# A change to a kernel

A Trainium2 kernel in raw Bass. Each change is traced through the code before it is run; then its result is given, and at the end why.

## The inputs

From the reference program:

~~~python
kernel_name = 'mk_macaron_d2_jaxref_r8_a8c8f8'
~~~

The reference program's inputs, by name, type and shape:

~~~text
L0_attn_x: float32 [1, 2048, 128]
L0_attn_Wq: float32 [128, 128]
L0_attn_Wk: float32 [128, 128]
L0_attn_Wv: float32 [128, 128]
L0_attn_Wo: float32 [128, 128]
L0_ffn_Wr: float32 [8, 128]
L0_ffn_We: float32 [8, 128, 128]
L1_attn_Wq: float32 [128, 128]
L1_attn_bq: float32 [128]
L1_attn_Wk: float32 [128, 128]
L1_attn_bk: float32 [128]
L1_attn_Wv: float32 [128, 128]
L1_attn_bv: float32 [128]
L1_attn_Wo: float32 [128, 128]
L1_attn_bo: float32 [128]
L1_ffn_Wr: float32 [128, 8]
L1_ffn_br: float32 [8]
L1_ffn_W1: float32 [8, 128, 512]
L1_ffn_b1: float32 [8, 512]
L1_ffn_W2: float32 [8, 512, 128]
L1_ffn_b2: float32 [8, 128]
~~~

## The kernel

This version passes the check below. Parts that the changes do not touch are left out, as marked.

~~~python
from contextlib import ExitStack
import concourse.bass as bass
from concourse import mybir
F32 = mybir.dt.float32
BF16 = mybir.dt.bfloat16
I32 = mybir.dt.int32
U32 = mybir.dt.uint32
ALU = mybir.AluOpType
ACT = mybir.ActivationFunctionType
AX = mybir.AxisListType
P = 128
D = 128
N = 2048
T = N // P
BANK = 512
NC = N // BANK
TC = BANK // P
EPS = 1e-5
E = 8
CAP = int(N * 2 / E * 1.5) + 1
BIG = 3.0e38
LA_EPS = 1e-6
H = 16
HD = D // H
HID = 512
HC = HID // P
ROW = D + 1
TOKENS_KEPT = 8
W1_COLS = HID + HC
NT = N // P + E
SCALE = float(HD) ** -0.5
LAYERS = ["top2", "linear", "top2", "top1", "softmax", "top1"]
GH = 4
UNITS = (H // GH) * NC
TERMS = 9
KROWS = TERMS * HD
KFULL = KROWS + 2
PAD_FROM = KROWS // 32 * 32
KEY_TILES = N // P
STEPS = KEY_TILES * GH
RING = 8
SLOTS = GH * TC * 2
AHEAD = 8
def macaron(nc, x_in, wq0, wk0, wv0, wo0, wr0, we0, wq1, bq1, wk1, bk1, wv1, bv1, wo1, bo1,
            wr1, br1, w11, b11, w21, b21, out):
    with ExitStack() as ctx:
        def sb(name, shape, dt=F32):
            return ctx.enter_context(nc.sbuf_tensor(name, shape, dt))
        def sem(name):
            return ctx.enter_context(nc.semaphore(name))
        X = sb("X", [P, N])
        XN = sb("XN", [P, N])
        XT = sb("XT", [P, N])
        WQKV0 = sb("WQKV0", [P, 3 * D])
        WO0 = sb("WO0", [P, D])
        WR0 = sb("WR0", [P, E])
        WE0 = sb("WE0", [P, E * D])
        WQKV1 = sb("WQKV1", [P, 3 * D])
        WO1 = sb("WO1", [P, D])
        QKV_BIAS = sb("QKV_BIAS", [P, 3])
        BO1 = sb("BO1", [P, D])
        WR1 = sb("WR1", [P, E])
        BR1 = sb("BR1", [P, E])
        W1 = sb("W1", [P, E * W1_COLS])
        W2 = sb("W2", [P, E * HC * D])
        ident = sb("ident", [P, P])
        upper = sb("upper", [P, P], BF16)
        ones = sb("ones", [P, P], BF16)
        desc = sb("desc", [P, T * E])
        block_diag = sb("block_diag", [P, D])
        steps128 = sb("steps128", [P, E * T])
        tile_no = sb("tile_no", [P, NT * E])
        ones8 = sb("ones8", [P, E])
        row_no = sb("row_no", [P, T + NT])
        stats = sb("stats", [P, T * 6])
        small = sb("small", [P, 12 * T])
        route = sb("route", [P, 7 * T * E])
        mask = sb("mask", [P, (T + 1) * E], BF16)
        gate = sb("gate", [P, T * E])
        dest = sb("dest", [P, T], U32)
        slot_token = sb("slot_token", [P, TOKENS_KEPT], U32)
        tile_expert = sb("tile_expert", [P, NT], I32)
        plan = sb("plan", [P, 8 * E])
        plan_big = sb("plan_big", [P, NT * E])
        arena = sb("arena", [P, 16384])
        probs = sb("probs", [P, RING * BANK])
        osb = sb("osb", [P, UNITS * BANK])
        VCUR = sb("VCUR", [P, 2 * KEY_TILES * GH * 32])
        blank_rows = osb[:, 0:NT * ROW].rearrange("p (j r) -> p j r", r=ROW)
        VALL = XN
        psum = ctx.enter_context(nc.psum_tensor("psum", [P, 8 * BANK], F32))
        def bank(b, n=1):
            return psum[:, b * BANK:(b + n) * BANK]
        sorted_in = {k: nc.dram_tensor(f"sorted_in{k}", [NT * P, ROW], F32, kind="Internal").ap()
                     for k, kind in enumerate(LAYERS) if kind == "top1"}
        y_dram = nc.dram_tensor("y_rows", [N + NT * P, D], F32, kind="Internal").ap()
        q_dram = nc.dram_tensor("q_parts", [H, 3, HD, N], BF16, kind="Internal").ap()
        k_dram = nc.dram_tensor("k_parts", [3, D, N], BF16, kind="Internal").ap()
        def col(i, n=T):
            return small[:, i * T:i * T + n]
        def te(i):
            return route[:, i * T * E:(i + 1) * T * E].rearrange("p (t e) -> p t e", e=E)
        def over_experts(ap, m=T):
            return ap.unsqueeze(2).broadcast_to([P, m, E])
        x_loaded = [sem(f"x_loaded{c}") for c in range(NC)]
        consts_done = sem("consts_done")
        w_router = sem("w_router")
        w_top2 = sem("w_top2")
        w_linear = sem("w_linear")
        w_top1 = sem("w_top1")
        w_softmax = sem("w_softmax")
        blank_rows_ready = sem("blank_rows_ready")
        zero_rows_done = sem("zero_rows_done")
        out_stored = sem("out_stored")
        y_in = [sem(f"y_in{c}") for c in range(NC)]
        CONSTS = 24
        stats_done, moments, var_ready, std_ready, normed, turned, xt_ready = (
            sem(n) for n in ("stats_done", "moments", "var_ready", "std_ready", "normed", "turned", "xt_ready"))
        offset_ready, normed_too = sem("offset_ready"), sem("normed_too")
        MOMENTS = 7
        def wait_normed(eng, s, tiles):
            eng.wait_ge(normed, s["k"] * (T // 2) + min(tiles, T // 2))
            if tiles > T // 2:
                eng.wait_ge(normed_too, s["k"] * (T // 2) + tiles - T // 2)
        def layer_sems(k, kind):
            names = []
            if kind in ("top2", "top1"):
                names += ["logits_ready", "routing", "mask_ready", "ranks_ready", "gate_ready"]
            if kind == "top2":
                names += ["gap_ready", "gap_exp", "y_ready", "weighted", "added", "added_too"]
            if kind == "linear":
                names += ["q_raw", "q_neg", "q_exp", "q_done", "kv_raw", "k_neg", "k_exp", "k_done",
                          "v_done", "kv_sum", "kv_blocks", "num_ready", "den_free", "norm_chain",
                          "o_ready", "o_turned", "ot_ready", "out_ready", "added"]
            if kind == "top1":
                names += ["rows_scattered", "bias_in", "t1_done", "xs_ready", "tokens_ready", "numbers_in", "w1_ready", "b2_ready", "h_done",
                          "bias_done", "gelu_done", "y_done", "y_ready", "added"]
                names += [f"xs_in{u}" for u in range(4)] + [f"ys_out{u}" for u in range(4)]
            if kind == "softmax":
                names += ["proj_raw", "part1", "rest1", "part2", "part3", "parts_out",
                          "first_head_in0", "first_head_in1", "first_head_in2", "first_head_in3", "v_raw", "v_all", "pads_done", "group_in", "v_cur", "o_bank_free", "max_raw",
                          "max_read", "max_ready", "max_turned", "shift_split", "shift_in", "exp_loaded", "score_ready",
                          "exp_done", "pv_done", "o_turned", "o_recip", "o_scaled", "a_turned",
                          "a_ready", "out_ready", "bo_added", "added"]
            return {"k": k, "kind": kind} | {n: sem(f"L{k}_{n}") for n in names}
        S = [layer_sems(k, kind) for k, kind in enumerate(LAYERS)]
        def wait_x(eng, k, t):
            if k == 0:
                eng.wait_ge(x_loaded[t // TC], 16)
            elif S[k - 1]["kind"] == "top2":
                eng.wait_ge(S[k - 1]["added_too"], 8 * (t // 4 + 1))
                if t >= 2:
                    eng.wait_ge(S[k - 1]["added"], 16 * ((t + 2) // 4))
            elif S[k - 1]["kind"] == "top1":
                eng.wait_ge(S[k - 1]["added"], t + 1)
            else:
                eng.wait_ge(S[k - 1]["added"], t // TC + 1)
        ROWS_AT = 2 * N
        def xn_tile(s, t):
            if s["kind"] == "top1":
                return arena[:, ROWS_AT + t * ROW:ROWS_AT + t * ROW + D]
            return XN[:, t * D:(t + 1) * D]
        def norm_vector(vec, s):
            st = stats[:, :].rearrange("p (t s) -> p t s", s=6)
            mean_even, m2_even, mean_odd, m2_odd = st[:, :, 1], st[:, :, 2], st[:, :, 4], st[:, :, 5]
            mean_sum, mean_dif, m2, mean, dif2, dvar, var, std, rstd, offset = (col(i) for i in range(10))
            for t in range(T):
                wait_x(vec, s["k"], t)
                nc.vector.bn_stats(st[:, t, :], X[:, t * P:(t + 1) * P]).then_inc(stats_done, 1)
            vec.wait_ge(stats_done, s["k"] * T + T)
            nc.vector.tensor_tensor(mean_sum, mean_even, mean_odd, ALU.add).then_inc(moments, 1)
            nc.vector.tensor_tensor(mean_dif, mean_even, mean_odd, ALU.subtract).then_inc(moments, 1)
            nc.vector.tensor_tensor(m2, m2_even, m2_odd, ALU.add).then_inc(moments, 1)
            vec.wait_ge(moments, s["k"] * MOMENTS + 2)
            nc.vector.tensor_tensor(dif2, mean_dif, mean_dif, ALU.mult).then_inc(moments, 1)
            nc.vector.tensor_scalar(mean, mean_sum, 0.5, None, ALU.mult).then_inc(moments, 1)
            vec.wait_ge(moments, s["k"] * MOMENTS + 4)
            nc.vector.scalar_tensor_tensor(out=dvar, in0=dif2, scalar=D / 4, in1=m2, op0=ALU.mult,
                                           op1=ALU.add).then_inc(moments, 1)
            vec.wait_ge(moments, s["k"] * MOMENTS + 6)
            nc.vector.tensor_scalar(var, dvar, 1.0 / D, EPS, ALU.mult, ALU.add).then_inc(var_ready, 1)
            vec.wait_ge(std_ready, s["k"] + 1)
            nc.vector.reciprocal(rstd, std).then_inc(moments, 1)
            vec.wait_ge(moments, s["k"] * MOMENTS + 7)
            nc.vector.scalar_tensor_tensor(out=offset, in0=mean, scalar=-1.0, in1=rstd, op0=ALU.mult,
                                           op1=ALU.mult).then_inc(offset_ready, 1)
            for t in range(T // 2):
                nc.vector.tensor_scalar(xn_tile(s, t), X[:, t * P:(t + 1) * P], mean[:, t:t + 1],
                                        rstd[:, t:t + 1], ALU.subtract, ALU.mult).then_inc(normed, 1)
        def norm_scalar(act, s):
            act.wait_ge(var_ready, s["k"] + 1)
            nc.scalar.activation(col(7), col(6), ACT.Sqrt).then_inc(std_ready, 1)
            rstd, offset = col(8), col(9)
            act.wait_ge(offset_ready, s["k"] + 1)
            for t in range(T // 2, T):
                nc.scalar.activation(xn_tile(s, t), X[:, t * P:(t + 1) * P], ACT.Identity,
                                     bias=offset[:, t:t + 1], scale=rstd[:, t:t + 1]).then_inc(normed_too, 1)
            for c in range(NC):
                act.wait_ge(turned, s["k"] * NC + c + 1)
                nc.scalar.activation(XT[:, c * BANK:(c + 1) * BANK], bank(c), ACT.Copy).then_inc(xt_ready, 1)
        def warm_up(n):
            for _ in range(n):
                nc.tensor.matmul(bank(0), ones[:, :], ones[:, :].unsqueeze(1).broadcast_to([P, BANK // P, P]),
                                 start=True, stop=True)
        def norm_tensor(pe, s):
            pe.wait_ge(consts_done, CONSTS)
            pe.wait_ge(stats_done, s["k"] * T + T - 3)
            warm_up(8)
            for c in range(NC):
                wait_normed(pe, s, TC * (c + 1))
                for i in range(TC):
                    t = c * TC + i
                    mm = nc.tensor.transpose(psum[:, t * P:(t + 1) * P], xn_tile(s, t), ident[:, :])
                mm.then_inc(turned, 1)
        LG = bank(6)[:, 0:T * E]
        RANK = bank(7)[:, 0:(T + 1) * E]
        def logits_tensor(pe, s, w):
            if w is WR0:
                pe.wait_ge(w_router, 16)
            else:
                pe.wait_ge(w_top1, 16 * 5)
            for t in range(T):
                pe.wait_ge(xt_ready, s["k"] * NC + t // TC + 1)
                mm = nc.tensor.matmul(LG[:, t * E:(t + 1) * E], XT[:, t * P:(t + 1) * P], w[:, :],
                                      start=True, stop=True)
            mm.then_inc(s["logits_ready"], 1)
        def ranks_tensor(pe, s):
            pe.wait_ge(s["mask_ready"], 1)
            nc.tensor.matmul(RANK, upper[:, :], mask[:, :], start=True, stop=False)
            for d in range(1, T + 1):
                mm = nc.tensor.matmul(RANK[:, d * E:], ones[:, :], mask[:, 0:(T + 1 - d) * E],
                                      start=False, stop=(d == T))
            mm.then_inc(s["ranks_ready"], 1)
        def pick(vec, s, n, logits, largest, one_hot, work, work_max):
            nc.vector.tensor_reduce(largest, logits, AX.X, ALU.max).then_inc(s["routing"], 1)
            vec.wait_ge(s["routing"], n + 1)
            nc.vector.tensor_tensor(work, logits, over_experts(largest), ALU.is_equal).then_inc(s["routing"], 1)
            vec.wait_ge(s["routing"], n + 2)
            nc.vector.tensor_tensor(work, work, desc[:, :].rearrange("p (t e) -> p t e", e=E),
# ... lines 240 to 246 left out
        ADD_ORDER = [(e, 2) for e in range(E // 2)]
# ... lines 248 to 250 left out
        def top2_tensor(pe, s):
# ... lines 252 to 254 left out
            def experts(t):
                u = t % 4
                if t >= 4 and u < 2:
                    pe.wait_ge(s["weighted"], E * (2 * (t // 4 - 1) + u + 1))
                if t >= 4 and u >= 2:
                    pe.wait_ge(s["added"], 16 * (t // 4 - 1) + ADD_ORDER.index((E - 1, u)) + 1)
                for half in range(2):
                    mm = nc.tensor.matmul(bank(2 * u + half), XT[:, t * P:(t + 1) * P],
                                          WE0[:, half * BANK:(half + 1) * BANK], start=True, stop=True)
                mm.then_inc(s["y_ready"], 1)
            pe.wait_ge(xt_ready, s["k"] * NC + NC)
            for t in range(2):
                experts(t)
# ... lines 268 to 272 left out
        def top2_vector(vec, s):
            norm_vector(vec, s)
            L, L2, first, second, work, g1, g2 = (te(i) for i in range(7))
            top, top2, work_max, gap, gap_e, total, w_first, w_second = (col(i) for i in range(8))
            vec.wait_ge(s["logits_ready"], 1)
            nc.vector.tensor_copy(route[:, 0:T * E], LG).then_inc(s["routing"], 1)
# ... lines 279 to 290 left out
            vec.wait_ge(s["routing"], n + 1)
            nc.vector.reciprocal(w_first, total).then_inc(s["routing"], 1)
            vec.wait_ge(s["routing"], n + 2)
            nc.vector.tensor_tensor(w_second, w_first, gap_e, ALU.mult).then_inc(s["routing"], 1)
# ... lines 295 to 316 left out
        def weighted_at(i, u, first_expert, experts):
            return arena[:, bass.ds(i * (2 * E * D) + (u * E * D + first_expert * D), experts * D)]
        def top2_scalar(act, s):
            norm_scalar(act, s)
            act.wait_ge(s["gap_ready"], 1)
            nc.scalar.activation(col(4), col(3), ACT.Exp).then_inc(s["gap_exp"], 1)
            act.wait_ge(s["gate_ready"], 1)
            with act.Fori(0, T // 4) as i:
# ... lines 325 to 349 left out
        QF = arena[:, 0:N]
        KF = arena[:, N:2 * N]
        VF = arena[:, 2 * N:2 * N + T * (D + 1)].rearrange("p (t d) -> p t d", d=D + 1)
        la = 3 * N + 64
        QNEG = arena[:, la:la + 2 * BANK]
        KNEG = arena[:, la + 2 * BANK:la + 4 * BANK]
        KV = arena[:, la + 4 * BANK:la + 4 * BANK + D + H]
        DEN = arena[:, la + 5 * BANK:la + 5 * BANK + 2 * TC * H]
        ON = arena[:, la + 6 * BANK:la + 8 * BANK]
        ONT = arena[:, la + 8 * BANK:la + 10 * BANK]
        def linear_tensor(pe, s):
            norm_tensor(pe, s)
            pe.wait_ge(w_linear, 16 * 4)
            for c in range(NC):
                pe.wait_ge(xt_ready, s["k"] * NC + c + 1)
                if c >= 2:
                    pe.wait_ge(s["q_done"], c - 1)
# ... lines 367 to 386 left out
            def numerators(c):
                if c >= 2:
                    pe.wait_ge(s["o_ready"], 2 * (c - 1))
                for i in range(TC):
                    t = c * TC + i
                    at = (i % 2) * (D + H)
                    mm = nc.tensor.matmul(bank(1 + 2 * (c % 2) + i // 2)[:, at:at + D + H], QF[:, t * P:(t + 1) * P],
                                          KV, start=True, stop=True)
                mm.then_inc(s["num_ready"], 1)
            def turn(c):
                pe.wait_ge(s["o_ready"], 2 * (c + 1))
                if c >= 1:
                    pe.wait_ge(s["ot_ready"], c)
                for i in range(TC):
                    at = (c % 2) * BANK + i * P
                    mm = nc.tensor.transpose(bank(5)[:, i * P:(i + 1) * P], ON[:, at:at + P], ident[:, :])
                mm.then_inc(s["o_turned"], 1)
            def project(c):
                pe.wait_ge(s["ot_ready"], c + 1)
                if c >= 2:
                    pe.wait_ge(s["added"], c - 1)
                for i in range(TC):
                    at = (c % 2) * BANK + i * P
                    mm = nc.tensor.matmul(bank(6 + c % 2)[:, i * D:(i + 1) * D], ONT[:, at:at + P],
                                          WO0[:, :], start=True, stop=True)
                mm.then_inc(s["out_ready"], 1)
# ... lines 413 to 415 left out
            for c in range(NC):
                if c + 1 < NC:
                    numerators(c + 1)
                turn(c)
                if c >= 1:
                    project(c - 1)
            project(NC - 1)
        def linear_vector(vec, s):
# ... lines 424 to 429 left out
                def k_raw(n):
                    return bank(6 + n % 2).rearrange("p (i x) -> p i x", i=2)[:, :, 0:D]
                def k_neg(n):
                    return KNEG[:, (n % 2) * BANK:(n % 2) * BANK + 2 * D].rearrange("p (i x) -> p i x", i=2)
# ... lines 434 to 445 left out
            vec.wait_ge(s["kv_sum"], 1)
            vec.wait_ge(consts_done, CONSTS)
            nc.vector.tensor_tensor(KV[:, 0:D], bank(0)[:, 0:D], block_diag[:, :], ALU.mult).then_inc(s["kv_blocks"], 1)
            nc.vector.tensor_scalar(KV[:, D:].unsqueeze(2), block_diag[:, :].rearrange("p (h d) -> p h d", d=HD)[:, :, 0:1],
                                    bank(0)[:, D:D + 1], None, ALU.mult).then_inc(s["kv_blocks"], 1)
            for c in range(NC + 1):
                if c < NC:
# ... lines 453 to 458 left out
                    vec.wait_ge(s["norm_chain"], 2 * c + 1)
                    nc.vector.reciprocal(den, den).then_inc(s["norm_chain"], 1)
                    vec.wait_ge(s["norm_chain"], 2 * c + 2)
                    if c >= 2:
# ... lines 463 to 494 left out
        XS_IN = [arena[:, o + u * ROW:o + (u + 1) * ROW] for u in range(4)]
        o += 4 * ROW
        XS = [arena[:, o + u * P:o + (u + 1) * P] for u in range(2)]
        o += 2 * P
        YS = [arena[:, o + u * D:o + (u + 1) * D] for u in range(4)]
        HB = [probs[:, u * HID:(u + 1) * HID] for u in range(2)]
        HG = [probs[:, (2 + u) * HID:(3 + u) * HID] for u in range(2)]
# ... lines 502 to 505 left out
        YG = XT
        def sorted_steps(eng, step):
            for j in range(6):
                step(j, j % 4, True, j)
            with eng.Fori(0, (NT - 8) // 4) as i:
                for j in range(6, 10):
                    step(i * 4 + j, j % 4, False, None)
            for j in range(NT - 2, NT + 1):
                step(j, j % 4, True, j)
        def nth_top1(s):
            return LAYERS[:s["k"] + 1].count("top1")
        def expert_of(eng, j):
            where = tile_expert[0:1, j:j + 1] if isinstance(j, int) else tile_expert[0:1, bass.ds(j, 1)]
            return eng.value_load(where, min_val=0, max_val=E - 1)
# ... lines 520 to 526 left out
                def exists(lag):
                    return not static or 0 <= at - lag < NT
                def back(lag):
                    return not static or at - lag >= 0
# ... lines 531 to 562 left out
        def top1_vector(vec, s):
            norm_vector(vec, s)
            L, first, work, ranked = te(0), te(2), te(4), te(5)
            top, work_max, slot = col(0), col(2), col(3)
            vec.wait_ge(s["logits_ready"], 1)
            vec.wait_ge(w_top1, 16 * 5)
# ... lines 569 to 605 left out
            def rows_out(j, v):
                nc.vector.tensor_copy(XS[v % 2], bank(v % 2)[:, 0:P]).then_inc(s["xs_ready"], 1)
                at = slice(j % TOKENS_KEPT, j % TOKENS_KEPT + 1) if isinstance(j, int) else bass.ds(j & (TOKENS_KEPT - 1), 1)
                nc.vector.tensor_copy(slot_token[:, at], XS_IN[v][:, D:]).then_inc(s["tokens_ready"], 1)
            def step(j, u, static, at):
                def exists(lag):
                    return not static or 0 <= at - lag < NT
                def back(lag):
                    return not static or at - lag >= 0
# ... lines 615 to 649 left out
            def weights_out(j, v):
                e = expert_of(act, j)
                nc.scalar.activation(W1S[v % 2], W1[:, bass.ds(e * W1_COLS, W1_COLS)], ACT.Copy).then_inc(s["w1_ready"], 1)
                nc.scalar.activation(B2S[v % 4], B2[:, bass.ds(e * D, D)], ACT.Copy).then_inc(s["b2_ready"], 1)
            def step(j, u, static, at):
                def exists(lag):
                    return not static or 0 <= at - lag < NT
                def back(lag):
                    return not static or at - lag >= 0
# ... lines 659 to 675 left out
        def top1_gpsimd(pool, s):
            pool.wait_ge(stats_done, (s["k"] + 1) * T)
            rows = arena[:, ROWS_AT:ROWS_AT + T * ROW].rearrange("p (t r) -> p t r", r=ROW)
            nc.gpsimd.tensor_copy(rows[:, :, D:], row_no[:, 0:T].unsqueeze(2)).then_inc(s["numbers_in"], 1)
# ... lines 680 to 711 left out
        GCOLS = GH * 2 * N
        QS = arena[:, 0:GCOLS // 2].bitcast(BF16)
        KS = arena[:, GCOLS // 2:GCOLS].bitcast(BF16)
        PARTS = [osb[:, i * 3 * N // 2:(i + 1) * 3 * N // 2].bitcast(BF16) for i in range(2)]
        REST = probs
        vcur = VCUR[:, :].rearrange("p (b t h c) -> p b t h c", b=2, t=KEY_TILES, h=GH)
        VHALF = KEY_TILES * GH * 32
# ... lines 719 to 722 left out
        AO = XN
        AOT = XT
        recips = sb("recips", [P, 2 * GH * TC])
        def side_of(n):
            return 1 - n // NC
        def parts_of(n):
            c = n % NC
            return PARTS[side_of(n)].rearrange("p (a n) -> p a n", a=3)[:, :, c * BANK:(c + 1) * BANK]
        def rest_of(n):
            return REST[:, (n % 2) * BANK:(n % 2 + 1) * BANK]
        def bias_of(n):
            return QKV_BIAS[:, side_of(n):side_of(n) + 1]
        def q_at(u):
            return (u & 7) * (GH * BANK)
        def k_at(u):
            return ((u >> 2) & 1) * N
        def cols(buf, rows, base, at, n):
            if isinstance(at, int):
                return buf[0:rows, base + at:base + at + n]
            return buf[0:rows, bass.ds(at + base, n)]
        def cols_from(rows, at, n):
            return rows[:, at:at + n] if isinstance(at, int) else rows[:, bass.ds(at, n)]
        def turn_on_tensor(pe, s, u, more):
            pe.wait_ge(s["max_ready"], u + 1)
            if more:
                pe.wait_ge(s["max_read"], (u + 1) * SLOTS + 1)
            nc.tensor.transpose(bank(3)[0:GH * TC, 0:P], minus_max[:, :], ident[:, :]).then_inc(s["max_turned"], 1)
        HEAD_IN = 16 * (3 + 1)
        REST_IN = 16 * (NC - 1) * GH
        GROUP_IN = 16 * (3 + NC) * GH
        def group_in(u):
            return (u >> 2) * GROUP_IN + REST_IN
        def max_matmuls(pe, s, u, slot):
            head, tile, half = slot // (2 * TC), (slot // 2) % TC, slot % 2
            first = isinstance(u, int) and u == 0
            second = isinstance(u, int) and u == 1
            for part in range(2):
                if part == 0:
                    if first and slot % (2 * TC) == 0:
                        pe.wait_ge(s[f"first_head_in{head}"], HEAD_IN)
                    if slot == 0 and not first:
                        pe.wait_ge(s["group_in"], group_in(u))
                    if slot >= 2 or not first:
                        pe.wait_ge(s["max_read"], u * SLOTS + (slot - 1))
                    if slot == (0 if second else 2) and not first:
                        pe.wait_ge(s["shift_split"], u)
                mm = nc.tensor.matmul(bank(3 + 2 * (slot % 2) + part),
# ... lines 770 to 775 left out
        OUT_STEPS = GH + 1
        def turn_outputs(pe, s, c, g):
            n = c * GH + g
            pe.wait_ge(s["o_bank_free"], g * NC + c + 2)
            if n >= 2:
                pe.wait_ge(s["o_scaled"], n - 1)
            for i in range(TC):
                at = (g * NC + c) * BANK + i * P
                mm = nc.tensor.transpose(bank(3 + n % 2)[:, i * P:(i + 1) * P], osb[:, at:at + P], ident[:, :])
            mm.then_inc(s["o_turned"], 1)
        def turn_heads(pe, s, c):
            pe.wait_ge(s["o_scaled"], (c + 1) * GH)
            if c >= 1:
                pe.wait_ge(s["a_ready"], c)
            for i in range(TC):
                t = c * TC + i
                mm = nc.tensor.transpose(bank(5)[:, i * P:(i + 1) * P], AO[:, t * P:(t + 1) * P], ident[:, :])
            mm.then_inc(s["a_turned"], 1)
        def project_chunk(pe, s, c):
            pe.wait_ge(s["a_ready"], c + 1)
            if c >= 1:
                pe.wait_ge(s["added"], c)
            for i in range(TC):
                t = c * TC + i
                mm = nc.tensor.matmul(bank(6)[:, i * D:(i + 1) * D], AOT[:, t * P:(t + 1) * P],
                                      WO1[:, :], start=True, stop=True)
            mm.then_inc(s["out_ready"], 1)
        def output_step(pe, s, at):
            c, g = at // OUT_STEPS, at % OUT_STEPS
            if g == 1 and c >= 1:
                project_chunk(pe, s, c - 1)
            if g == 0 and c >= 1:
                turn_heads(pe, s, c - 1)
            if g < GH and c < NC:
                turn_outputs(pe, s, c, g)
        def softmax_tensor(pe, s):
            norm_tensor(pe, s)
            pe.wait_ge(w_softmax, 16 * 8)
            for i, side in enumerate((1, 0)):
                for c in range(NC):
                    n = i * NC + c
                    pe.wait_ge(xt_ready, s["k"] * NC + c + 1)
                    if n >= 2:
                        pe.wait_ge(s["part1"], n - 1)
                        pe.wait_ge(s["rest1"], n - 1)
                    nc.tensor.matmul(bank(4 + n % 2), WQKV1[:, side * D:(side + 1) * D],
                                     XT[:, c * BANK:(c + 1) * BANK], start=True, stop=True).then_inc(s["proj_raw"], 1)
            for c in range(NC):
                if c >= 2:
                    pe.wait_ge(s["v_all"], c - 1)
                for i in range(TC):
                    t = c * TC + i
                    mm = nc.tensor.matmul(bank(6 + c % 2)[:, i * D:(i + 1) * D], XT[:, t * P:(t + 1) * P],
                                          WQKV1[:, 2 * D:3 * D], start=True, stop=True)
                mm.then_inc(s["v_raw"], 1)
            def scores(n, kt, j):
                i = kt * GH + j
                if i == 0:
                    pe.wait_ge(s["shift_in"], (n + 1) * 32)
                    if not (isinstance(n, int) and n == 0):
                        pe.wait_ge(s["exp_done"], n * STEPS)
                if i >= 3:
                    pe.wait_ge(s["exp_done"], n * STEPS + (i - 2))
                nc.tensor.matmul(bank(i % 3),
                                 cols(KS, KFULL, j * 2 * N + kt * P, k_at(n), P),
                                 cols(QS, KFULL, j * BANK, q_at(n), BANK), start=True,
                                 stop=True).then_inc(s["score_ready"], 1)
            def values(n, kt, parity):
                pe.wait_ge(s["exp_done"], n * STEPS + GH * (kt + 1))
                if kt == 0:
                    pe.wait_ge(s["v_cur"], n + 1)
                    pe.wait_ge(s["o_bank_free"], n + 1)
                for j in range(GH):
                    slot = (kt * GH + j) % RING
                    mm = nc.tensor.matmul(bank(7)[32 * j:32 * j + 32, :], vcur[:, parity, kt, j, :],
                                          probs[:, slot * BANK:(slot + 1) * BANK], start=(kt == 0),
                                          stop=(kt == KEY_TILES - 1))
                mm.then_inc(s["pv_done"], 1)
            def unit(n, parity, maxima, next_maxima):
                for kt in range(KEY_TILES):
                    fill = []
                    slot = AHEAD + 2 * kt
                    if slot < SLOTS:
                        if maxima:
                            fill = [max_matmuls(pe, s, n + 1, slot), max_matmuls(pe, s, n + 1, slot + 1)]
                    elif next_maxima:
                        fill = [max_matmuls(pe, s, n + 2, slot - SLOTS), max_matmuls(pe, s, n + 2, slot + 1 - SLOTS)]
                    turn = maxima and slot == SLOTS
                    values_after = 1 if turn else GH - 1 if maxima else GH - 2
                    for j in range(GH):
                        scores(n, kt, j)
                        if turn and j == 2:
                            turn_on_tensor(pe, s, n + 1, next_maxima)
                        if fill:
                            next(fill[j // 2])
                        if j == values_after:
                            if kt >= 1:
                                values(n, kt - 1, parity)
                            elif not (isinstance(n, int) and n == 0):
                                values(n - 1, KEY_TILES - 1, 1 - parity)
                    if not maxima:
                        output_step(pe, s, kt)
            for half_read in ("part1", "rest1"):
                pe.wait_ge(s[half_read], 2 * NC)
            pe.wait_ge(s["v_all"], NC - 1)
            pe.wait_ge(s["o_bank_free"], 1)
            for slot in range(SLOTS):
                for _ in max_matmuls(pe, s, 0, slot):
                    pass
            turn_on_tensor(pe, s, 0, False)
            for slot in range(AHEAD):
                for _ in max_matmuls(pe, s, 1, slot):
                    pass
            unit(0, 0, True, True)
            with pe.Fori(0, UNITS // 2 - 2) as m:
                unit(m * 2 + 1, 1, True, True)
                unit(m * 2 + 2, 0, True, True)
            unit(UNITS - 3, 1, True, True)
            unit(UNITS - 2, 0, True, False)
            pe.wait_ge(s["shift_split"], UNITS)
            pe.wait_ge(s["max_read"], UNITS * SLOTS)
            unit(UNITS - 1, 1, False, False)
            values(UNITS - 1, KEY_TILES - 1, 1)
            for at in range(KEY_TILES, OUT_STEPS * NC + 2):
                output_step(pe, s, at)
        def softmax_vector(vec, s):
            norm_vector(vec, s)
            for n in range(2 * NC + 1):
                if n < 2 * NC:
                    vec.wait_ge(s["part1"], n + 1)
                    if n >= 2:
                        vec.wait_ge(s["part3"], n - 1)
                    nc.vector.scalar_tensor_tensor(out=rest_of(n), in0=bank(4 + n % 2), scalar=bias_of(n),
                                                   in1=parts_of(n)[:, 0, :], op0=ALU.add,
                                                   op1=ALU.subtract).then_inc(s["rest1"], 1)
                if n >= 1:
                    vec.wait_ge(s["part2"], n)
                    nc.vector.tensor_tensor(parts_of(n - 1)[:, 2, :], rest_of(n - 1), parts_of(n - 1)[:, 1, :],
                                            ALU.subtract).then_inc(s["part3"], 1)
            def read_max(u, slot):
                if slot == 0 and not (isinstance(u, int) and u == 0):
                    vec.wait_ge(s["max_ready"], u)
                vec.wait_ge(s["max_raw"], u * SLOTS + (slot + 1))
                nc.vector.tensor_reduce(halves[:, slot:slot + 1], bank(3 + 2 * (slot % 2), 2), AX.X,
                                        ALU.max).then_inc(s["max_read"], 1)
            def join_halves(u):
                vec.wait_ge(s["max_read"], (u + 1) * SLOTS)
                nc.vector.tensor_reduce(minus_max[:, :], halves[:, :].rearrange("p (m h) -> p m h", h=2), AX.X,
                                        ALU.max, negate=True).then_inc(s["max_ready"], 1)
            def split_shift(u):
                vec.wait_ge(s["max_turned"], u + 1)
                if not (isinstance(u, int) and u == 0):
                    vec.wait_ge(s["shift_in"], u * 32)
                nc.vector.tensor_copy(shift_parts[:, 0:P], bank(3)[0:GH * TC, 0:P]).then_inc(s["rest1"], 1)
                vec.wait_ge(s["rest1"], 2 * NC + u + 1)
                nc.vector.tensor_tensor(shift_parts[:, P:2 * P], bank(3)[0:GH * TC, 0:P], shift_parts[:, 0:P],
                                        ALU.subtract).then_inc(s["shift_split"], 1)
            def unit(n, next_maxima):
                for slot in range(AHEAD, SLOTS):
                    read_max(n + 1, slot)
                join_halves(n + 1)
                if next_maxima:
                    read_max(n + 2, 0)
                split_shift(n + 1)
                if next_maxima:
                    for slot in range(1, AHEAD):
                        read_max(n + 2, slot)
# ... lines 943 to 952 left out
            for c in range(NC):
                if c == 1:
                    vec.wait_ge(s["bo_added"], T)
                for g in range(H // GH):
                    if g == 2 and c >= 1:
                        add_chunk(vec, s, c - 1)
                    n = c * GH + g
                    r = recips[:, (n % 2) * GH * TC:(n % 2 + 1) * GH * TC].rearrange("p (i j) -> p i j", i=TC)
                    turned = bank(3 + n % 2).rearrange("p (i j r) -> p i j r", i=TC, j=GH)
                    vec.wait_ge(s["o_turned"], n + 1)
                    nc.vector.reciprocal(r, turned[:, :, :, HD]).then_inc(s["o_recip"], 1)
                    vec.wait_ge(s["o_recip"], n + 1)
                    ao = AO[:, c * BANK:(c + 1) * BANK].rearrange("p (i g j d) -> p i g j d", i=TC, g=H // GH, j=GH)
                    nc.vector.tensor_tensor(ao[:, :, g, :, :], turned[:, :, :, 0:HD],
                                            r.unsqueeze(3).broadcast_to([P, TC, GH, HD]), ALU.mult).then_inc(s["o_scaled"], 1)
            add_chunk(vec, s, NC - 1)
        def add_chunk(vec, s, c):
            vec.wait_ge(s["out_ready"], c + 1)
            x_chunk = X[:, c * BANK:(c + 1) * BANK]
            nc.vector.tensor_tensor(x_chunk, bank(6), x_chunk, ALU.add).then_inc(s["added"], 1)
        def softmax_scalar(act, s):
# ... lines 974 to 988 left out
            def keep_outputs(n):
                act.wait_ge(s["pv_done"], (n + 1) * KEY_TILES)
                to = osb[:, n * BANK:(n + 1) * BANK] if isinstance(n, int) else osb[:, bass.ds(n * BANK, BANK)]
                nc.scalar.activation(to, bank(7), ACT.Copy).then_inc(s["o_bank_free"], 1)
            def unit(n, last):
                first = isinstance(n, int) and n == 0
                for i in range(STEPS):
                    kt = i // GH
                    act.wait_ge(s["score_ready"], n * STEPS + (i + 1))
                    if i % GH == 0 and not (first and kt < RING // GH):
                        act.wait_ge(s["pv_done"], n * KEY_TILES + (kt - RING // GH + 1))
                    slot = i % RING
                    nc.scalar.activation(probs[:, slot * BANK:(slot + 1) * BANK], bank(i % 3), ACT.Exp,
                                         scale=SCALE).then_inc(s["exp_done"], 1)
                    if i == GH - 1 and not first:
                        keep_outputs(n - 1)
                    if last and i % GH == GH - 1 and kt % OUT_STEPS == 0 and kt > 0:
                        heads_out(kt // OUT_STEPS - 1)
            def heads_out(c):
                act.wait_ge(s["a_turned"], c + 1)
                nc.scalar.activation(AOT[:, c * BANK:(c + 1) * BANK], bank(5), ACT.Identity,
                                     bias=QKV_BIAS[:, 2:3]).then_inc(s["a_ready"], 1)
# ... lines 1011 to 1018 left out
        def softmax_pads(pool, s):
            for before in S[:s["k"]]:
                if before["kind"] == "linear":
                    pool.wait_ge(before["added"], NC)
            pool.wait_ge(consts_done, CONSTS)
            nc.gpsimd.memset(KS[PAD_FROM:KFULL, :], 1.0).then_inc(s["pads_done"], 1)
            pool.wait_ge(s["pads_done"], 1)
            nc.gpsimd.memset(VCUR[:, :], 0.0).then_inc(s["pads_done"], 1)
            pool.wait_ge(s["pads_done"], 2)
            nc.gpsimd.memset(VCUR[:, :].rearrange("p (a c) -> p a c", c=32)[:, :, HD:HD + 1], 1.0).then_inc(s["pads_done"], 1)
# ... lines 1029 to 1057 left out
            def load_k(g, j, done):
                for i in range(3):
                    rows = slice(i * 3 * HD, (i + 1) * 3 * HD)
                    part = bass.AP(k_dram.tensor, (i * D + (g * GH + j) * HD) * N, [[0, 3], [N, HD], [1, N]])
                    at = j * 2 * N + (g % 2) * N
                    sp.dma_start(KS[rows, at:at + N], part).then_inc(done, 16)
            def load_q(g, j, c, done):
                at = (((g % 2) * NC + c) * GH + j) * BANK
                head = bass.AP(q_dram.tensor, (g * GH + j) * 3 * HD * N + c * BANK, [[0, 3], [N, 3 * HD], [1, BANK]])
                sp.dma_start(QS[0:KROWS, at:at + BANK], head).then_inc(done, 16)
            def load_heads(g, heads):
                for j in heads:
                    load_k(g, j, s["group_in"])
                    for c in range(NC):
                        load_q(g, j, c, s["group_in"])
            def put_shift(u, place):
                sp.wait_ge(s["shift_split"], u + 1)
                for part in range(2):
                    row = KROWS + part
                    sp.dma_start(cols_from(QS[row:row + 1, :], place * (GH * BANK), GH * BANK),
                                 shift_parts[:, part * P:(part + 1) * P]).then_inc(s["shift_in"], 16)
# ... lines 1079 to 1109 left out
        vector_of = {"top2": top2_vector, "linear": linear_vector, "top1": top1_vector, "softmax": softmax_vector}
        scalar_of = {"top2": top2_scalar, "linear": linear_scalar, "top1": top1_scalar, "softmax": softmax_scalar}
        block = ctx.enter_context(nc.Block())
        @block.sync
        def _(sp):
            x_rows = x_in.rearrange("a (t p) d -> p (a t) d", p=P)
            X3 = X[:, :].rearrange("p (t d) -> p t d", d=D)
            for c in range(NC):
                sp.dma_start(X3[:, c * TC:(c + 1) * TC, :], x_rows[:, c * TC:(c + 1) * TC, :]).then_inc(x_loaded[c], 16)
            sp.dma_start(WR0[:, :], wr0).then_inc(w_router, 16)
            sp.dma_start(WE0[:, :].rearrange("p (e f) -> p e f", e=E), we0.rearrange("e d f -> d e f")).then_inc(w_top2, 16)
            for i, w in enumerate((wq0, wk0, wv0)):
                sp.dma_start(WQKV0[:, i * D:(i + 1) * D], w).then_inc(w_linear, 16)
            sp.dma_start(WO0[:, :], wo0).then_inc(w_linear, 16)
            sp.dma_start(WR1[:, :], wr1).then_inc(w_top1, 16)
            sp.dma_start(BR1[:, :], br1.partition_broadcast(P)).then_inc(w_top1, 16)
            w1_table = W1[:, :].rearrange("p (e h) -> p e h", e=E)
            sp.dma_start(w1_table[:, :, 0:HID], w11.rearrange("e d h -> d e h")).then_inc(w_top1, 16)
            sp.dma_start(w1_table[:, :, HID:], b11.rearrange("p (e c) -> p e c", e=E)).then_inc(w_top1, 16)
            sp.dma_start(W2[:, :].rearrange("p (a d) -> p a d", d=D), w21.rearrange("e (c p) d -> p (e c) d", p=P)).then_inc(w_top1, 16)
            for i, w in enumerate((wq1, wk1, wv1)):
                sp.dma_start(WQKV1[:, i * D:(i + 1) * D], w).then_inc(w_softmax, 16)
            sp.dma_start(WO1[:, :], wo1).then_inc(w_softmax, 16)
            for i, b in enumerate((bq1, bk1, bv1)):
                sp.dma_start(QKV_BIAS[:, i:i + 1], b).then_inc(w_softmax, 16)
            sp.dma_start(BO1[:, :], bo1.partition_broadcast(P)).then_inc(w_softmax, 16)
            sp.wait_ge(blank_rows_ready, 2)
            for rows in sorted_in.values():
                sp.dma_start(rows.rearrange("(j p) c -> p j c", p=P), blank_rows).then_inc(zero_rows_done, 16)
            for s in S:
                if s["kind"] == "top1":
                    top1_sync(sp, s)
                if s["kind"] == "softmax":
                    softmax_sync(sp, s)
            out_rows = out.rearrange("a (t p) d -> p (a t) d", p=P)
            for c in range(NC):
                wait_x(sp, len(LAYERS), (c + 1) * TC - 1)
                sp.dma_start(out_rows[:, c * TC:(c + 1) * TC, :], X3[:, c * TC:(c + 1) * TC, :]).then_inc(out_stored, 16)
            sp.wait_ge(out_stored, 16 * NC)
        @block.gpsimd
        def _(pool):
            nc.gpsimd.memset(ident[:, :], 0.0).then_inc(consts_done, 1)
            nc.gpsimd.memset(upper[:, :], 1.0).then_inc(consts_done, 1)
            nc.gpsimd.memset(ones[:, :], 1.0).then_inc(consts_done, 1)
            nc.gpsimd.memset(block_diag[:, :], 1.0).then_inc(consts_done, 1)
            nc.gpsimd.memset(ones8[:, :], 1.0).then_inc(consts_done, 1)
            nc.gpsimd.memset(mask[:, T * E:], 0.0).then_inc(consts_done, 1)
            for e in range(E):
                nc.gpsimd.memset(desc[:, :].rearrange("p (t e) -> p t e", e=E)[:, :, e:e + 1],
                                 float(E - e)).then_inc(consts_done, 1)
            pool.wait_ge(consts_done, 14)
            nc.gpsimd.affine_select(out=ident[:, :], in_=ident[:, :], compare_op=ALU.not_equal, fill=1.0, base=0,
                                    pattern=[[-1, P]], channel_multiplier=1).then_inc(consts_done, 1)
            nc.gpsimd.affine_select(out=upper[:, :], in_=upper[:, :], compare_op=ALU.is_gt, fill=0.0, base=0,
                                    pattern=[[1, P]], channel_multiplier=-1).then_inc(consts_done, 1)
            blocks = block_diag[:, :].rearrange("p (h d) -> p h d", d=HD)
            nc.gpsimd.affine_select(out=blocks, in_=blocks, compare_op=ALU.is_ge, fill=0.0, base=0,
                                    pattern=[[-HD, H], [0, HD]], channel_multiplier=1).then_inc(consts_done, 1)
            pool.wait_ge(consts_done, 17)
            nc.gpsimd.affine_select(out=blocks, in_=blocks, compare_op=ALU.is_ge, fill=0.0, base=HD - 1,
                                    pattern=[[HD, H], [0, HD]], channel_multiplier=-1).then_inc(consts_done, 1)
            iota_a = route[:, 0:E * T].bitcast(I32)
            iota_b = plan_big[:, :].bitcast(I32)
            nc.gpsimd.iota(iota_a.rearrange("p (e j) -> p e j", e=E), [[0, E], [P, T]], base=0,
                           channel_multiplier=0).then_inc(consts_done, 1)
            nc.gpsimd.iota(iota_b.rearrange("p (j e) -> p j e", e=E), [[1, NT], [0, E]], base=0,
                           channel_multiplier=0).then_inc(consts_done, 1)
            iota_c = route[:, E * T:E * T + T + NT].bitcast(I32)
            nc.gpsimd.iota(iota_c, [[P, T + NT]], base=0, channel_multiplier=1).then_inc(consts_done, 1)
            pool.wait_ge(consts_done, 21)
            nc.gpsimd.tensor_copy(steps128[:, :], iota_a).then_inc(consts_done, 1)
            nc.gpsimd.tensor_copy(tile_no[:, :], iota_b).then_inc(consts_done, 1)
            nc.gpsimd.tensor_copy(row_no[:, :], iota_c).then_inc(consts_done, 1)
            pool.wait_ge(consts_done, CONSTS)
            nc.gpsimd.memset(blank_rows, 0.0).then_inc(blank_rows_ready, 1)
            pool.wait_ge(blank_rows_ready, 1)
            nc.gpsimd.tensor_copy(blank_rows[:, :, D:], row_no[:, T:].unsqueeze(2)).then_inc(blank_rows_ready, 1)
            for s in S:
                for later in S[s["k"]:]:
                    linears = [b["k"] for b in S[:later["k"]] if b["kind"] == "linear"]
                    if later["kind"] == "softmax" and s["k"] == max(linears, default=-1) + 1:
                        softmax_pads(pool, later)
                if s["kind"] == "top2":
                    top2_gpsimd(pool, s)
                if s["kind"] == "top1":
                    top1_gpsimd(pool, s)
                if s["kind"] == "softmax":
                    softmax_gpsimd(pool, s)
        @block.tensor
        def _(pe):
            for s in S:
                tensor_of[s["kind"]](pe, s)
        @block.vector
        def _(vec):
            vec.wait_ge(consts_done, CONSTS)
            for s in S:
                vector_of[s["kind"]](vec, s)
        @block.scalar
        def _(act):
            for s in S:
                scalar_of[s["kind"]](act, s)
def kernel(L0_attn_x, L0_attn_Wq, L0_attn_Wk, L0_attn_Wv, L0_attn_Wo, L0_ffn_Wr, L0_ffn_We, L1_attn_Wq,
           L1_attn_bq, L1_attn_Wk, L1_attn_bk, L1_attn_Wv, L1_attn_bv, L1_attn_Wo, L1_attn_bo, L1_ffn_Wr,
           L1_ffn_br, L1_ffn_W1, L1_ffn_b1, L1_ffn_W2, L1_ffn_b2):
    import numpy as np
    import concourse.bacc as bacc
    from concourse.bass_utils import run_bass_kernel_spmd
    def a(x):
        return np.ascontiguousarray(x)
    def turned(x):
        return np.ascontiguousarray(np.asarray(x).T)
    def row(x):
        return np.ascontiguousarray(x).reshape(-1)
    def column(x):
        return np.ascontiguousarray(x).reshape(-1, 1)
    arrays = {
        "x_in": a(L0_attn_x),
        "wq0": turned(L0_attn_Wq), "wk0": turned(L0_attn_Wk), "wv0": turned(L0_attn_Wv), "wo0": turned(L0_attn_Wo),
        "wr0": turned(L0_ffn_Wr), "we0": a(L0_ffn_We),
        "wq1": turned(L1_attn_Wq), "bq1": column(L1_attn_bq), "wk1": turned(L1_attn_Wk), "bk1": column(L1_attn_bk),
        "wv1": turned(L1_attn_Wv), "bv1": column(L1_attn_bv), "wo1": turned(L1_attn_Wo), "bo1": row(L1_attn_bo),
        "wr1": a(L1_ffn_Wr), "br1": row(L1_ffn_br), "w11": a(L1_ffn_W1), "b11": np.ascontiguousarray(np.asarray(L1_ffn_b1).reshape(E * HC, P).T),
        "w21": a(L1_ffn_W2), "b21": row(L1_ffn_b2),
    }
    nc = bacc.Bacc("TRN2", target_bir_lowering=False, num_devices=1)
    args = [nc.dram_tensor(name, v.shape, mybir.dt.from_np(v.dtype), kind="ExternalInput").ap()
            for name, v in arrays.items()]
    out = nc.dram_tensor("out", (1, N, D), F32, kind="ExternalOutput").ap()
# ... lines 1238 to 1241 left out
~~~

## The check

Each version is built for the chip and then run in the instruction-level simulator with its race detector on. The run must end, and the outputs must be finite and agree with the reference within bounds. A version can fail by a data race, a semaphore race, a deadlock, NaN or inf, wrong values, a read of memory that it has not written, or a refusal by the build. The simulator fills memory that was never written with NaN and refuses most reads of bytes that still belong to an earlier tile. The race detector takes semaphore waits and drains, with what follows from them, as order. Queue order serves between TensorE's matmuls and transposes, except in the row-tile case below; on another engine it does not order a compute instruction's write after an earlier compute instruction's read, whatever the distance. It also counts as data races, when nothing orders them, two engines on one PSUM bank and 32-partition quadrant, reads included; two matmuls from different row tiles of one tiling mode into one bank and quadrant; and two Pool instructions in which different Q7 cores both read or both write the same 16 partitions, the cores being counted from each operand's start partition. A wait on an engine's compute instruction covers its earlier compute instructions. Most reads of SBUF or PSUM bytes last written under another tensor's name are refused, padding included.

## Change 1, to the kernel above

~~~diff
--- before.py
+++ after.py
@@ -71,6 +71,7 @@
         steps128 = sb("steps128", [P, E * T])
         tile_no = sb("tile_no", [P, NT * E])
         ones8 = sb("ones8", [P, E])
+        minus_half = sb("minus_half", [P, T])
         row_no = sb("row_no", [P, T + NT])
         stats = sb("stats", [P, T * 6])
         small = sb("small", [P, 12 * T])
@@ -113,11 +114,11 @@
         zero_rows_done = sem("zero_rows_done")
         out_stored = sem("out_stored")
         y_in = [sem(f"y_in{c}") for c in range(NC)]
-        CONSTS = 24
-        stats_done, moments, var_ready, std_ready, normed, turned, xt_ready = (
-            sem(n) for n in ("stats_done", "moments", "var_ready", "std_ready", "normed", "turned", "xt_ready"))
+        CONSTS = 25
+        stats_done, moments, var_ready, rstd_ready, normed, turned, xt_ready = (
+            sem(n) for n in ("stats_done", "moments", "var_ready", "rstd_ready", "normed", "turned", "xt_ready"))
         offset_ready, normed_too = sem("offset_ready"), sem("normed_too")
-        MOMENTS = 7
+        MOMENTS = 6
         def wait_normed(eng, s, tiles):
             eng.wait_ge(normed, s["k"] * (T // 2) + min(tiles, T // 2))
             if tiles > T // 2:
@@ -163,7 +164,7 @@
         def norm_vector(vec, s):
             st = stats[:, :].rearrange("p (t s) -> p t s", s=6)
             mean_even, m2_even, mean_odd, m2_odd = st[:, :, 1], st[:, :, 2], st[:, :, 4], st[:, :, 5]
-            mean_sum, mean_dif, m2, mean, dif2, dvar, var, std, rstd, offset = (col(i) for i in range(10))
+            mean_sum, mean_dif, m2, mean, dif2, dvar, var, rstd, offset = (col(i) for i in range(9))
             for t in range(T):
                 wait_x(vec, s["k"], t)
                 nc.vector.bn_stats(st[:, t, :], X[:, t * P:(t + 1) * P]).then_inc(stats_done, 1)
@@ -179,18 +180,18 @@
                                            op1=ALU.add).then_inc(moments, 1)
             vec.wait_ge(moments, s["k"] * MOMENTS + 6)
             nc.vector.tensor_scalar(var, dvar, 1.0 / D, EPS, ALU.mult, ALU.add).then_inc(var_ready, 1)
-            vec.wait_ge(std_ready, s["k"] + 1)
-            nc.vector.reciprocal(rstd, std).then_inc(moments, 1)
-            vec.wait_ge(moments, s["k"] * MOMENTS + 7)
+            vec.wait_ge(rstd_ready, s["k"] + 1)
             nc.vector.scalar_tensor_tensor(out=offset, in0=mean, scalar=-1.0, in1=rstd, op0=ALU.mult,
                                            op1=ALU.mult).then_inc(offset_ready, 1)
             for t in range(T // 2):
                 nc.vector.tensor_scalar(xn_tile(s, t), X[:, t * P:(t + 1) * P], mean[:, t:t + 1],
                                         rstd[:, t:t + 1], ALU.subtract, ALU.mult).then_inc(normed, 1)
+        def norm_gpsimd(pool, s):
+            pool.wait_ge(var_ready, s["k"] + 1)
+            nc.gpsimd.tensor_tensor(col(7), col(6), minus_half[:, :], ALU.pow).then_inc(rstd_ready, 1)
+            pool.wait_ge(rstd_ready, s["k"] + 1)
         def norm_scalar(act, s):
-            act.wait_ge(var_ready, s["k"] + 1)
-            nc.scalar.activation(col(7), col(6), ACT.Sqrt).then_inc(std_ready, 1)
-            rstd, offset = col(8), col(9)
+            rstd, offset = col(7), col(8)
             act.wait_ge(offset_ready, s["k"] + 1)
             for t in range(T // 2, T):
                 nc.scalar.activation(xn_tile(s, t), X[:, t * P:(t + 1) * P], ACT.Identity,
@@ -864,7 +865,7 @@
                     values_after = 1 if turn else GH - 1 if maxima else GH - 2
                     for j in range(GH):
                         scores(n, kt, j)
-                        if turn and j == 2:
+                        if turn and j == GH - 1:
                             turn_on_tensor(pe, s, n + 1, next_maxima)
                         if fill:
                             next(fill[j // 2])
@@ -1153,11 +1154,12 @@
             nc.gpsimd.memset(ones[:, :], 1.0).then_inc(consts_done, 1)
             nc.gpsimd.memset(block_diag[:, :], 1.0).then_inc(consts_done, 1)
             nc.gpsimd.memset(ones8[:, :], 1.0).then_inc(consts_done, 1)
+            nc.gpsimd.memset(minus_half[:, :], -0.5).then_inc(consts_done, 1)
             nc.gpsimd.memset(mask[:, T * E:], 0.0).then_inc(consts_done, 1)
             for e in range(E):
                 nc.gpsimd.memset(desc[:, :].rearrange("p (t e) -> p t e", e=E)[:, :, e:e + 1],
                                  float(E - e)).then_inc(consts_done, 1)
-            pool.wait_ge(consts_done, 14)
+            pool.wait_ge(consts_done, 15)
             nc.gpsimd.affine_select(out=ident[:, :], in_=ident[:, :], compare_op=ALU.not_equal, fill=1.0, base=0,
                                     pattern=[[-1, P]], channel_multiplier=1).then_inc(consts_done, 1)
             nc.gpsimd.affine_select(out=upper[:, :], in_=upper[:, :], compare_op=ALU.is_gt, fill=0.0, base=0,
@@ -1165,7 +1167,7 @@
             blocks = block_diag[:, :].rearrange("p (h d) -> p h d", d=HD)
             nc.gpsimd.affine_select(out=blocks, in_=blocks, compare_op=ALU.is_ge, fill=0.0, base=0,
                                     pattern=[[-HD, H], [0, HD]], channel_multiplier=1).then_inc(consts_done, 1)
-            pool.wait_ge(consts_done, 17)
+            pool.wait_ge(consts_done, 18)
             nc.gpsimd.affine_select(out=blocks, in_=blocks, compare_op=ALU.is_ge, fill=0.0, base=HD - 1,
                                     pattern=[[HD, H], [0, HD]], channel_multiplier=-1).then_inc(consts_done, 1)
             iota_a = route[:, 0:E * T].bitcast(I32)
@@ -1176,7 +1178,7 @@
                            channel_multiplier=0).then_inc(consts_done, 1)
             iota_c = route[:, E * T:E * T + T + NT].bitcast(I32)
             nc.gpsimd.iota(iota_c, [[P, T + NT]], base=0, channel_multiplier=1).then_inc(consts_done, 1)
-            pool.wait_ge(consts_done, 21)
+            pool.wait_ge(consts_done, 22)
             nc.gpsimd.tensor_copy(steps128[:, :], iota_a).then_inc(consts_done, 1)
             nc.gpsimd.tensor_copy(tile_no[:, :], iota_b).then_inc(consts_done, 1)
             nc.gpsimd.tensor_copy(row_no[:, :], iota_c).then_inc(consts_done, 1)
@@ -1185,6 +1187,7 @@
             pool.wait_ge(blank_rows_ready, 1)
             nc.gpsimd.tensor_copy(blank_rows[:, :, D:], row_no[:, T:].unsqueeze(2)).then_inc(blank_rows_ready, 1)
             for s in S:
+                norm_gpsimd(pool, s)
                 for later in S[s["k"]:]:
                     linears = [b["k"] for b in S[:later["k"]] if b["kind"] == "linear"]
                     if later["kind"] == "softmax" and s["k"] == max(linears, default=-1) + 1:
~~~

### Trace

1. The hunks, in order.
 - `minus_half = sb("minus_half", [P, T])` adds 64 bytes per partition.
 - `CONSTS` goes 24 to 25, `std_ready` becomes `rstd_ready`, and `MOMENTS` goes 7 to 6.
 - In `norm_vector`, `std` goes, so `rstd` is `col(7)` and `offset` is `col(8)`. The reciprocal and its two waits become one wait on `rstd_ready`.
 - `norm_gpsimd` is new: it raises `col(6)` to -0.5 into `col(7)`. `norm_scalar` loses its Sqrt and its `var_ready` wait.
 - In the softmax `unit`, the turn moves from j == 2 to j == 3 (bank 3, `max_turned`).
 - On Pool, one memset is added and the `consts_done` waits become 15, 18 and 22.
 - `norm_gpsimd(pool, s)` opens every layer on Pool.

2. Space. Growth is 64 bytes. The printed tensors with the largest sizes are `arena` 65536, `osb` 32768, `X`/`XN`/`XT` 24576, `W1` 16512, and `W2`, `probs`, `VCUR` at 16384 each. The printed list comes to about 207740 bytes including `recips`. The declarations of `halves`, `minus_max` and `shift_parts` are among the lines left out, so the total cannot be formed and gives no evidence of a refusal.

3. Constants count. The memsets are `ident`, `upper`, `ones`, `block_diag`, `ones8`, `minus_half` and `mask`, making 7. Eight for `desc` give 15, which matches the new first wait. Three selects give 18, matching the next. One select and three iotas give 22, matching again. Three copies give 25 = `CONSTS`. Pool waits for 25 before `blank_rows`, so the `minus_half` memset is complete, under its own name, before the first `pow` reads it.

4. Moments count. The increments are `mean_sum`, `mean_dif`, `m2`, `dif2`, `mean`, `dvar`: six. At k=0 the waits are 2, 4 and 6; at k=1 they are 8, 10 and 12; at k=5 they are 32, 34 and 36, and the total ends at 36. All increments come from Vector, and each layer's last wait takes all six before the next layer begins. Does dropping the seventh leave `mean` unordered before `offset` reads it? `mean` is the fifth increment, and the wait for 6 covers it.

5. The new handoff. Vector writes `var` in `col(6)` and increments `var_ready`; Pool waits for k+1, writes `col(7)` and increments `rstd_ready`; Vector waits for k+1 and computes `offset`. Scalar now waits only for `offset_ready` but reads `rstd` too. That increment belongs to a Vector instruction issued after the `rstd_ready` wait, so Pool's write reaches Scalar through the chain. Scalar's `mean`-derived bias is `col(8)`, the tile Vector just wrote. The normalisation is unchanged: (var)^-0.5 is what sqrt then reciprocal gave, and `EPS` keeps `var` positive.

6. Column reuse inside a layer. In top2, `w_first` is `col(6)` and `w_second` is `col(7)`, so Vector now overwrites `rstd`, where it previously overwrote only `std`. Could Scalar still be reading `rstd[:, t:t+1]` for tiles 8 to 15? Vector first does `vec.wait_ge(s["logits_ready"], 1)`. The logits matmuls wait for `xt_ready` up to chunk 3; those copies are Scalar instructions after all of the normalising ones, so the wait covers those reads. Pool's read of `col(6)` is covered by `rstd_ready`. The suspicion is answered by the logits chain.

7. Column reuse across layers. At k=1 Pool writes `col(7)`, last written by Vector as `w_second` and read by Vector in printed code. Pool waits for `var_ready` >= 2, and a wait on an instruction covers Vector's earlier ones. Scalar's layer-0 reads precede Vector's passing of `logits_ready`. In linear and softmax, Vector likewise waits on results computed from `XT` before its later work, as with `kv_sum` or `out_ready`. `col(8)` is rewritten by Vector under the same chain. The top1 columns printed are 0, 2 and 3; some lines of its Vector and Pool parts are left out.

8. Pool legality and neighbours. All three operands are fp32 SBUF, [P, 16], partition 0; the Trainium skill bars Pool from PSUM, and `small` and `minus_half` are not there. It does not say whether Pool takes `pow`; nothing printed refuses it. `softmax_pads` at k=2 memsets `KS[PAD_FROM:KFULL]` from partition 64, so its core 0 works where core 4 wrote `col(7)`. The GPSIMD page says consecutive Pool instructions are no barrier between cores. Here `pool.wait_ge(rstd_ready, s["k"] + 1)` stands between them, and orders both the reads and the write of the `pow`.

9. Deadlock on Pool's queue. At k=0, `norm_gpsimd` follows `blank_rows`, and `var_ready` needs only loaded X and constants. At k=1 Pool has finished issuing its top2 part, on whose `added_too` the statistics may depend. At k=2 it waits for statistics of the finished linear layer, and only then does `softmax_pads` wait for linear's `added`, already reached. At k=3, `top1_gpsimd` puts row numbers after the norm; the numbers feed scatters that come after normalised rows anyway. No printed wait before `var_ready` of layer k asks for Pool work of layer k. The middle of the Pool bodies is left out.

10. The moved turn. SLOTS = 4·4·2 = 32, so with AHEAD 8 the turn is at kt=12. For n=0: j=0 and j=1 issue slot 0 of unit 2 into banks 3 and 4. At j=2 slot 1's first part goes to bank 5, its wait being `max_read` >= 64, the whole of unit 1. At j=3 the turn waits `max_ready` >= 2 and `max_read` >= 65. Vector gives both: `join_halves(1)`, then `read_max(2, 0)`, which needs only slot 0. The transpose then overwrites bank 3 after its read. Slot 1's second part goes to bank 6, untouched by the turn.

11. After the turn, `split_shift(1)` waits `max_turned` >= 2 and reads bank 3. At kt=13 slot 2 of unit 2 would write bank 3, but waits `shift_split` >= 2, which that split supplies. In a middle trip the same numbers move by 32 per unit. In unit 14 `next_maxima` is false, `fill` is empty, and the turn waits only `max_ready` >= 16. The exponentials that `scores` at j=3 waits for do not wait on this turn, so it proceeds. No cycle appears.

12. Weighing. No count disagrees, and no ordering gap appears in the printed lines. What remains is Pool's `pow` legality, the uncounted space and unseen code. The riskiest new access is Vector's `w_second` over `rstd` in `col(7)`, closed by `vec.wait_ge(s["logits_ready"], 1)`. The forecast is a pass.

Verdict before the run: it passes the check (chance of passing: 84 in 100).

### Result

The version passed the check.

## Why change 1 passed

A near version failed with a data race:

~~~text
RaceCondition: Serialization hazard (Pool instruction with Q7 core 4 writing SBUF partitions 64-79 then Pool instruction with Q7 core 0 writing SBUF partitions 64-79): the earlier instruction is Pool instruction #67 and engine Pool is only synchronized with Pool instructions through #66 when the current instruction issues; two Q7 cores both reading, or both writing, the same 16 SBUF partitions at the same time can corrupt data and hang the Pool engine (seen on trn2 hardware). Make the Pool engine wait for the earlier instruction's completion before it issues the current one.
Earlier instruction:
[cut]
~~~

From that version to this one:

~~~diff
--- before.py
+++ after.py
@@ -190,4 +190,5 @@
             pool.wait_ge(var_ready, s["k"] + 1)
             nc.gpsimd.tensor_tensor(col(7), col(6), minus_half[:, :], ALU.pow).then_inc(rstd_ready, 1)
+            pool.wait_ge(rstd_ready, s["k"] + 1)
         def norm_scalar(act, s):
             rstd, offset = col(7), col(8)
~~~

The easiest place to break is layer 2 on Pool. The change puts `norm_gpsimd(pool, s)` before `softmax_pads(pool, later)`, so the `pow` into `col(7)` stands just before `nc.gpsimd.memset(KS[PAD_FROM:KFULL, :], 1.0)`. The `pow` starts at partition 0, so core 4 writes partitions 64-79. `PAD_FROM` is 72 // 32 * 32 = 64, so core 0 serves the memset's partitions 64 to 73.

The line that keeps this right is `pool.wait_ge(rstd_ready, s["k"] + 1)` at the end of `norm_gpsimd`. The near version lacks only that line. Its message gives core 4 and then core 0, both writing partitions 64-79, with Pool synchronized through #66 and not #67; #67 is likely this `pow`, followed by this memset. The waits already in `softmax_pads`, on the linear layer's `added` and on `consts_done`, do not cover it.

The rule comes from the message: two Q7 cores must not both read, or both write, the same 16 partitions without a wait or an explicit drain between. The Trainium skill's GPSIMD page agrees that consecutive Pool instructions are no barrier between cores. In the kernel before the change no `pow` stood there, and the wait on `before["added"]` put the finished linear layer between earlier Pool work and the memset.

The trace in hindsight. The forecast was right. Step 8 decided it: it found cores 4 and 0 on the same partitions and the wait between. Step 11 is false in "the same numbers move by 32 per unit": `max_turned`, `shift_split` and `max_ready` move by 1, and only the `max_read` target moves by 32. Step 2's "about 207740" is right for the list as printed before the change; with `minus_half` it is 207804 bytes. Its conclusion stands. The pass settles, for the check, the open doubts about Pool's `pow` and about space; no chip run shows either. Step 7 overstates in "read by Vector in printed code": the printed lines write `w_second` but show no read of it. Steps 7 and 9 rested partly on left-out Pool and Vector lines.

To carry over. When a compute instruction is moved onto Pool ahead of another whose operand starts at a different partition, count each one's Q7 cores from its own start partition and look for a wait on the first one's completion before the second issues.
